# A change to a kernel

A Trainium2 kernel in Tile for eight cores. Each change is traced through the code before it is run; then its result is given, and at the end why.

## The inputs

From the reference program:

~~~python
kernel_name = 'mk_decoder_preln_d1_seqx_r4_4657a9'
~~~

The reference program's inputs, by name, type and shape, before any split over the cores:

~~~text
x: bfloat16 [8, 256, 512]
ctx_2048: bfloat16 [8, 256, 512]
L0_attn_in_proj_w: bfloat16 [10272, 512]
L0_attn_conv_w: bfloat16 [6144, 1, 4]
L0_attn_conv_b: bfloat16 [6144]
L0_attn_dt_bias: bfloat16 [32]
L0_attn_A_log: bfloat16 [32]
L0_attn_D: bfloat16 [32]
L0_attn_norm_w: bfloat16 [4096]
L0_attn_out_proj_w: bfloat16 [512, 4096]
L0_ffn_gate_up_proj: bfloat16 [4, 512, 1024]
L0_ffn_down_proj: bfloat16 [4, 512, 512]
~~~

## The kernel

This version passes the check below.

~~~python
import numpy as np
from contextlib import ExitStack
import concourse.bass as bass
import concourse.tile as tile
from concourse import mybir
from concourse.libnrt import ArmIdentity, logical_to_physical_core_id
from concourse.replica_groups import get_dma_mask_from_physical
ALL = ("core_a", "core_b", "hbm")
F32 = mybir.dt.float32
BF = mybir.dt.bfloat16
ACT = mybir.ActivationFunctionType
OP = mybir.AluOpType
AX = mybir.AxisListType
def input_shard_spec():
    return {"x": (ALL, None, None), "ctx_2048": (ALL, None, None)}
def _consts():
    ident = np.eye(128, dtype=np.float32)
    U = np.triu(np.ones((128, 128), np.float32))
    am = np.zeros((128, 128), np.float32)
    bm = np.zeros((128, 128), np.float32)
    for k in range(32):
        for i in range(4):
            am[96 + k, 4 * k + i] = 2.0 ** (30 * i)
            bm[96 + k, 4 * k + i] = -(2.0 ** (-14 - 30 * i))
        bm[96 + k, : 4 * k] = -(2.0**20)
    P = np.zeros((128, 128), np.float32)
    for tok in range(128):
        P[tok, (tok % 4) * 32 + tok // 4] = 1
    sel = np.zeros((128, 32), np.float32)
    for k in range(96):
        sel[k, k % 32] = 1
    bo = np.kron(np.eye(4), np.ones((32, 32))).astype(np.float32)
    mm = np.zeros((128, 4, 4), np.float32)
    for i in range(80):
        if i % 64 < 16:
            mm[i, (i % 64) // 4, i % 4] = 1
    return np.concatenate([ident, U, np.ones((128, 128), np.float32), bm, P, sel, bo, mm.reshape(128, 16), am], 1)
def kernel(tc, ins, outs):
    nc = tc.nc
    out = outs[0]
    x, ctx = ins["x"], ins["ctx_2048"]
    w_in, conv_w, conv_b = ins["L0_attn_in_proj_w"], ins["L0_attn_conv_w"], ins["L0_attn_conv_b"]
    w_out = ins["L0_attn_out_proj_w"]
    gup, dwn = ins["L0_ffn_gate_up_proj"], ins["L0_ffn_down_proj"]
    cnp = _consts()
    CW = cnp.shape[1]
    cd = nc.inline_tensor(cnp.astype(mybir.dt.np(BF)), name="kconst")
    V, S, G, T = nc.vector, nc.scalar, nc.gpsimd, nc.tensor
    with ExitStack() as st:
        cp = st.enter_context(tc.sbuf_pool(name="const", bufs=1))
        ps = st.enter_context(tc.psum_pool(name="ps", bufs=1))
        def bank(tag, bufs, shape, dt=F32, name=None):
            return ps.tile(shape, dt, name=name or tag, tag=tag, bufs=bufs)
        ET = mybir.EngineType
        st.enter_context(tc.manual_schedule(engines={ET.SP, ET.PE, ET.DVE, ET.Activation, ET.Pool}))
        def load_w(r0, R):
            w = wp.tile([128, 4, R], BF, name="w%d" % R, tag="w%d" % R, bufs=(1 if R == 32 else NW))
            nc.sync.dma_start_transpose(out=w[:], in_=w_in[r0 : r0 + R, :])
            return w
        NW = 8
        x_sb = cp.tile([128, 2, 512], BF, name="x_sb")
        S.dma_start(out=x_sb[:], in_=x[0].rearrange("(t p) e -> p t e", p=128))
        cst = cp.tile([128, CW], BF, name="cst")
        S.dma_start(out=cst[:], in_=cd[:, :])
        prm = cp.tile([48, 768], BF, name="prm")
        G.memset(prm[:, 640:768], 0.0)
        rows = cp.tile([128, 96], BF, name="rows")
        ctx_sb = cp.tile([128, 2, 512], BF, name="ctx_sb")
        cz = cp.tile([128, 8, 512], BF, name="cz")
        G.memset(cz[:], 0.0)
        wk = st.enter_context(tc.sbuf_pool(name="wk", bufs=1))
        wp = st.enter_context(tc.sbuf_pool(name="wst", bufs=1))
        wdt = load_w(10240, 32)
        nc.sync.dma_start(out=prm[:, 0:512], in_=conv_w.rearrange("(j p) o k -> j (p o k)", p=128))
        nc.sync.dma_start(out=prm[:, 512:640], in_=conv_b.rearrange("(j p) -> j p", p=128))
        nc.sync.dma_start(out=prm[0:32, 640:768], in_=ins["L0_attn_norm_w"].rearrange("(j p) -> j p", p=128))
        wbc = [load_w(8192, 512)]
        for i, n in enumerate(["L0_attn_dt_bias", "L0_attn_A_log", "L0_attn_D"]):
            nc.sync.dma_start(out=rows[:, 32 * i : 32 * i + 32], in_=ins[n][:].partition_broadcast(128))
        wbc += [load_w(8192 + 512 * i, 512) for i in range(1, 4)]
        wX, wZ, Wo = [], [], []
        for i in range(8):
            wX.append(load_w(4096 + 512 * i, 512))
            wZ.append(load_w(512 * i, 512))
            if i in (0, 2, 4, 7):
                j = min(i // 2, 3)
                wo = wp.tile([128, 8, 512], BF, name="wo", tag="wo", bufs=3)
                Wo.append(wo)
                nc.sync.dma_start_transpose(out=wo[:], in_=w_out[:, 1024 * j : 1024 * j + 1024])
            if i == 1:
                nc.sync.dma_start(out=ctx_sb[:], in_=ctx[0].rearrange("(t p) e -> p t e", p=128))
                for j in range(4):
                    nc.sync.dma_start(out=cz[32 * j : 32 * j + 32].rearrange("p (t j) e -> p t j e", t=2)[:, :, j, :],
                                      in_=ctx[0].rearrange("(t j p) e -> j p t e", t=2, j=4)[j])
        gu, dn = [], []
        for hf in range(2):
            for e in range(4):
                w = wp.tile([128, 4, 512], BF, name="wgu", tag="w512", bufs=NW)
                nc.sync.dma_start(out=w[:], in_=gup[e].rearrange("(k p) f -> p k f", p=128)[:, :, 512 * hf : 512 * hf + 512])
                gu.append(w)
        for q in range(2):
            w = wp.tile([128, 8, 512], BF, name="wo", tag="wo", bufs=3)
            for e in range(2):
                nc.sync.dma_start(out=w[:, 4 * e : 4 * e + 4, :], in_=dwn[2 * q + e].rearrange("(k p) f -> p k f", p=128))
                dn.append(w[:, 4 * e : 4 * e + 4, :])
        ident = cst[:, 0:128]
        Ub = cst[:, 128:384]
        ones_bf = cst[:, 256:384]
        bmask = cst[:, 384:512]
        perm = cst[:, 512:640]
        sel = cst[:, 640:672]
        bones = cst[:, 672:800]
        mm = cst[:, 800:816].rearrange("p (j m) -> p j m", j=4)
        amask = cst[:, 816:944]
        S.preload_act_table_set("natural_log_exp_and_others")
        mhalf = cp.tile([128, 2], F32, name="mhalf")
        V.memset(mhalf[:], -0.5)
        idf = cp.tile([128, 2, 128], F32, name="idf")
        wmt = cp.tile([128, 512], BF, name="wmt")
        V.memset(wmt[:], 0.001)
        xnT = cp.tile([128, 4, 256], BF, name="xnT")
        prT = cp.tile([128, 6, 48], F32, name="prT")
        ndt = cp.tile([128, 2, 32], F32, name="ndt")
        c96 = cp.tile([128, 384], BF, name="c96")
        selm = cp.tile([128, 32, 128], BF, name="selm")
        ctxT = cp.tile([128, 4, 8, 33], BF, name="ctxT")
        mxr = cp.tile([128, 16], BF, name="mxr")
        neg = cp.tile([16, 128], BF, name="neg")
        kmx = cp.tile([128, 2], F32, name="kmx")
        P = [cp.tile([128, 4, 512], BF, name="P%d" % i) for i in range(2)]
        rf = cp.tile([128, 96], F32, name="rf")
        x1 = [cp.tile([128, 512], F32, name="x1_%d" % t) for t in range(2)]
        qn = [cp.tile([128, 512], BF, name="qn%d" % t) for t in range(2)]
        flag = cp.tile([1, 2], mybir.dt.int32, name="flag")
        GE = (ET.PE, ET.DVE, ET.Activation)
        SC = float(1.0 / np.sqrt(np.float32(32.0)))
        pa = st.enter_context(tc.sbuf_pool(name="pa", bufs=1))
        BC = pa.tile([128, 16, 256], BF, name="BC")
        CBm = pa.tile([128, 8, 384], BF, name="CBm")
        P.append(BC[:, 0:8].rearrange("p (n a) b -> p n (a b)", n=4))
        P.append(selm[:, 0:16].rearrange("p (n a) b -> p n (a b)", n=4))
        def stats(src, mv, sp):
            stt = sp.tile([128, 6], F32, name="lnst", tag="lnst", bufs=2)
            V.bn_stats(stt[:], src)
            V.bn_aggr(mv, stt[:])
        def rsq(var, n, mul, eps, sp):
            tmp = sp.tile([128, n], F32, name="rst%d" % n, tag="rst%d" % n, bufs=2)
            rs = sp.tile([128, n], F32, name="rsv%d" % n, tag="rsv%d" % n, bufs=2)
            V.tensor_scalar(tmp[:], var, mul, eps, OP.mult, OP.add)
            G.tensor_tensor(rs[:], tmp[:], mhalf[:, 0:n], OP.pow)
            return rs
        def warm(n):
            d = bank("a", 3, [128, 512], name="warm")
            for _ in range(n):
                T.matmul(d[:], wmt[:, 0:128], wmt[:], start=True, stop=True)
        zps = []
        for i in range(4):
            zp = pa.tile([128, 2, 260], BF, name="zp%d" % i)
            G.memset(zp[:, :, 0:4], 0.0)
            zps.append(zp)
        xn = pa.tile([128, 2, 512], BF, name="xn")
        mv = pa.tile([128, 2, 2], F32, name="l1mv")
        for t in range(2):
            stats(x_sb[:, t, :], mv[:, t, :], pa)
        rs = rsq(mv[:, :, 1], 2, 1.0, 1e-5, pa)
        warm(6)
        Uf = pa.tile([128, 256], F32, name="Uf")
        V.tensor_copy(Uf[:], Ub)
        for t in range(2):
            V.tensor_scalar(xn[:, t, :], x_sb[:, t, :], mv[:, t, 0:1], rs[:, t : t + 1], OP.subtract, OP.mult)
        tpp = bank("b", 3, [128, 6, 48], BF)
        for k in range(4):
            T.transpose(tpp[:, k, :], prm[:, 0:512].rearrange("j (p k) -> j p k", k=4)[:, :, k], ident[0:48, 0:48])
        T.transpose(tpp[:, 4, :], prm[:, 512:640], ident[0:48, 0:48])
        T.transpose(tpp[:, 5, :], prm[:, 640:768], ident[0:48, 0:48])
        warm(5)
        for t in range(2):
            tp = bank("c", 2, [128, 4, 128], BF)
            for k in range(4):
                T.transpose(tp[:, k, :], xn[:, t, 128 * k : 128 * k + 128], ident)
            if t == 0:
                V.tensor_copy(xnT[:, :, 0:128], tp[:])
            else:
                V.tensor_copy(xnT[:, :, 128:256], tp[:])
        V.tensor_copy(prT[:], tpp[:])
        V.tensor_copy(rf[:], rows[:])
        f = lambda n, sh: pa.tile(sh, F32, name=n, bufs=1)
        eA = f("eA", [128, 32])
        S.activation(eA[:], rf[:, 32:64], ACT.Exp)
        def diag(blk, n):
            dg = pa.tile([128, n, 128], BF, name="dg", tag="dg%d" % n, bufs=4)
            G.affine_select(out=dg[:], in_=prT[:, 0:n, blk : blk + 1].to_broadcast([128, n, 128]),
                            compare_op=OP.is_equal, fill=0.0, base=0, pattern=[[0, n], [-1, 128]], channel_multiplier=1)
            return dg
        def mk_DI(g):
            d = pa.tile([128, 4, 128], BF, name="DIg", tag="DIg", bufs=L + 1)
            for i in range(4):
                h = 4 * g + i
                G.affine_select(out=d[:, i, :], in_=rf[:, 64 + h : 65 + h].to_broadcast([128, 128]),
                                compare_op=OP.is_equal, fill=0.0, base=0, pattern=[[-1, 128]], channel_multiplier=1)
            return d
        def mk_sel(q):
            G.tensor_copy(selm[0:96, 8 * q : 8 * q + 8], sel[0:96, 8 * q : 8 * q + 8, None].to_broadcast([96, 8, 128]))
            G.tensor_copy(selm[96:128, 8 * q : 8 * q + 8], amask[96:128, None, :].to_broadcast([32, 8, 128]))
        dps = bank("c", 2, [128, 2, 32])
        for t in range(2):
            for k in range(4):
                T.matmul(dps[:, t, :], xnT[:, k, 128 * t : 128 * t + 128], wdt[:, k, :], start=(k == 0), stop=(k == 3))
        v = f("v", [128, 2, 32])
        V.tensor_tensor(v[:], dps[:], rf[:, None, 0:32].to_broadcast([128, 2, 32]), OP.add)
        av_ = f("av", [128, 2, 32])
        V.scalar_tensor_tensor(av_[:], v[:], -1.0, v[:], OP.mult, OP.max)
        ev = f("ev", [128, 2, 32])
        S.activation(ev[:], av_[:], ACT.Exp, scale=-1.0)
        lg = f("lg1", [128, 2, 32])
        S.activation(lg[:], ev[:], ACT.Ln, bias=1.0)
        dt_f = f("dtf", [128, 2, 32])
        V.scalar_tensor_tensor(dt_f[:], v[:], 0.0, lg[:], OP.max, OP.add)
        dcl = f("dcl", [128, 2, 32])
        V.tensor_scalar(dcl[:], dt_f[:], 1e-37, None, OP.max)
        ldt = f("ldt", [128, 2, 32])
        S.activation(ldt[:], dcl[:], ACT.Ln)
        a3 = f("a3", [128, 2, 3, 32])
        for t in range(2):
            V.scalar_tensor_tensor(a3[:, t], dt_f[:, t : t + 1, :].to_broadcast([128, 3, 32]), -1.0,
                                   eA[:, None, :].to_broadcast([128, 3, 32]), OP.mult, OP.mult)
        def cums():
            cc = bank("c", 2, [128, 2, 32])
            T.matmul(cc[:, 0, :], Uf[:, 0:128], a3[:, 0, 0, :], start=True, stop=True)
            T.matmul(cc[:, 1, :], Uf[:, 0:128], a3[:, 1, 0, :], start=True, stop=False)
            T.matmul(cc[:, 1, :], Uf[:, 128:256], a3[:, 0, 0, :], start=False, stop=True)
            cr = bank("c", 2, [96, 256])
            a3m = a3[:].rearrange("p t r h -> p t (r h)")
            T.matmul(cr[:], a3m[:, 0, :], Uf[:], start=True, stop=False)
            T.matmul(cr[:, 128:256], a3m[:, 1, :], Uf[:, 0:128], start=False, stop=True)
            V.tensor_tensor(ndt[:], ldt[:], cc[:], OP.subtract)
            H = pa.tile([96, 256], BF, name="cH", bufs=1)
            V.tensor_copy(H[:], cr[:])
            R1 = pa.tile([96, 256], F32, name="cR1", bufs=1)
            V.tensor_tensor(R1[:], cr[:], H[:], OP.subtract)
            V.tensor_copy(c96[0:32, 0:256], H[0:32, :])
            M1 = pa.tile([96, 256], BF, name="cM1", bufs=1)
            V.tensor_copy(M1[:], R1[:])
            V.tensor_tensor(R1[:], R1[:], M1[:], OP.subtract)
            V.tensor_copy(c96[32:64, 0:256], M1[32:64, :])
            V.tensor_copy(c96[64:96, 0:256], R1[64:96, :])
            V.tensor_copy(c96[0:96, 256:384], c96[0:96, 128:256])
        L = 3
        zi = [0]
        def proj(w, pr):
            p = bank("a", 3, [128, 2, 256])
            for b in range(2):
                c0 = (2 * pr + b) * 128
                for k in range(4):
                    T.matmul(p[:, b, :], w[:, k, c0 : c0 + 128], xnT[:, k, :], start=(k == 0), stop=(k == 3))
            return p
        def zpad(p):
            zp = zps[zi[0] % 4]
            zi[0] += 1
            S.copy(zp[:, :, 4:260], p[:])
            return zp
        def dconv(zp, blk0):
            acc = pa.tile([128, 2, 256], BF, name="cacc", tag="cacc", bufs=2)
            for b in range(2):
                blk = blk0 + b
                V.tensor_scalar(acc[:, b, :], zp[:, b, 4:260], prT[:, 3, blk : blk + 1], prT[:, 4, blk : blk + 1], OP.mult, OP.add)
            for k in (2, 1, 0):
                for b in range(2):
                    blk = blk0 + b
                    V.scalar_tensor_tensor(acc[:, b, :], zp[:, b, k + 1 : k + 257], prT[:, k, blk : blk + 1], acc[:, b, :], OP.mult, OP.add)
            return acc
        def bc_pe(i, zp, dgs):
            cv = bank("b", 3, [128, 2, 256])
            for b in range(2):
                for k in range(4):
                    T.matmul(cv[:, b, :], dgs[b][:, k, :], zp[:, b, k + 1 : k + 257], start=(k == 0), stop=(k == 3))
            return cv
        def bc_pe_silu(i, cv):
            for b in range(2):
                blk = 2 * i + b
                S.activation(BC[:, blk, :], cv[:, b, :], ACT.Silu, bias=prT[:, 4, 32 + blk : 33 + blk])
        def x_pe(zp, dgs):
            cv = bank("b", 3, [128, 2, 2, 128], name="xcv")
            for b in range(2):
                for t in range(2):
                    for k in range(4):
                        T.matmul(cv[:, t, b, :], zp[:, b, 128 * t + k + 1 : 128 * t + k + 129], dgs[b][:, k, :], start=(k == 0), stop=False)
                    T.matmul(cv[:, t, b, :], ones_bf, dgs[b][:, 4, :], start=False, stop=True)
            return cv
        def x_tr(acc):
            cv = bank("b", 3, [128, 2, 2, 128], BF, name="xtr")
            for b in range(2):
                for t in range(2):
                    T.transpose(cv[:, t, b, :], acc[:, b, 128 * t : 128 * t + 128], ident)
            return cv
        Xs, zs, Ds, Es, ys, hs = {}, {}, {}, {}, {}, {}
        def bc_exp(g, t):
            h0 = 4 * g
            E = Es[g, t] = pa.tile([128, 4, 128 + 128 * t], BF, name="E%d" % t, tag="E%d" % t, bufs=2 + t)
            if t == 0:
                bc = bank("a", 3, [128, 4, 128])
                for i in range(4):
                    T.matmul(bc[:, i, :], selm[:, h0 + i, :], c96[:, 0:128], start=True, stop=True)
                for i in range(4):
                    S.activation(E[:, i, :], bc[:, i, :], ACT.Exp, bias=ndt[:, 0, h0 + i : h0 + i + 1])
                return
            for j in range(2):
                bc = bank("a", 3, [128, 2, 256])
                for i in range(2):
                    T.matmul(bc[:, i, :], selm[:, h0 + 2 * j + i, :], c96[:, 128:384], start=True, stop=True)
                for i in range(2):
                    h = h0 + 2 * j + i
                    for s in range(2):
                        S.activation(E[:, 2 * j + i, 128 * s : 128 * s + 128], bc[:, i, 128 * s : 128 * s + 128], ACT.Exp, bias=ndt[:, s, h : h + 1])
        def em_cb(g, j, eng):
            E, g0 = Es[g, 1], 4 * (g % 2) + 2 * j
            eng.tensor_tensor(E[:, 2 * j : 2 * j + 2, :], E[:, 2 * j : 2 * j + 2, :], CBm[:, g0 : g0 + 2, 128:384], OP.mult)
        def em_d(g):
            E = Es[g, 1]
            V.tensor_tensor(E[:, :, 128:256], E[:, :, 128:256], Ds[g][:], OP.add)
        def emul(g, t):
            E, g0 = Es[g, t], 4 * (g % 2)
            if t == 0:
                V.tensor_tensor(E[:], E[:], CBm[:, g0 : g0 + 4, 0:128], OP.mult)
                V.tensor_tensor(E[:], E[:], Ds[g][:], OP.add)
                return
            em_cb(g, 0, V)
            em_cb(g, 1, V)
            em_d(g)
        def y_mm(g, t):
            E = Es.pop((g, t))
            y = ys[g, t] = bank("b", 3, [128, 4, 128], name="y")
            for i in range(4):
                for s in range(t + 1):
                    T.matmul(y[:, i, :], Xs[g][:, s, i, :], E[:, i, 128 * s : 128 * s + 128], start=(s == 0), stop=(s == t))
        def gate(g, t, eng=None):
            hT = pa.tile([128, 4, 128], BF, name="hT", tag="hT", bufs=4)
            V.tensor_tensor(hT[:], ys.pop((g, t))[:], zs[g][:, :, 128 * t : 128 * t + 128], OP.mult)
            h2 = pa.tile([128, 4, 128], BF, name="h2", tag="h2", bufs=2)
            (eng or G).tensor_tensor(h2[:], hT[:], hT[:], OP.mult)
            hs[g, t] = (hT, h2)
        def outp(g, t, tag="c"):
            op = bank(tag, 2 if tag == "c" else 3, [128, 512], name="op")
            for i in range(4):
                T.matmul(op[:], hs[g, t][0][:, i, :], Wo[g // 2][:, (4 * g + i) % 8, :], start=(i == 0), stop=(i == 3))
            return op
        def sumsq(l):
            ss = bank("b", 3, [128, len(l)], name="ss")
            for n, (g, t) in enumerate(l):
                h2 = hs.pop((g, t))[1]
                for i in range(4):
                    T.matmul(ss[:, n : n + 1], h2[:, i, :], ones_bf[:, 0:1], start=(i == 0), stop=(i == 3))
            return rsq(ss[:], len(l), 1.0 / 512, 1e-6, pa)
        def acc_x1(g, t, op, rs):
            V.scalar_tensor_tensor(x1[t][:], op[:], rs, x_sb[:, t, :] if g == 0 else x1[t][:], OP.mult, OP.add)
        def cb_mm(g):
            cb = bank("c", 2, [128, 384], name="cb")
            T.matmul(cb[:, 0:256], BC[:, g, 0:128], BC[:, 8 + g, :], start=True, stop=True)
            T.matmul(cb[:, 256:384], BC[:, g, 128:256], BC[:, 8 + g, 128:256], start=True, stop=True)
            V.tensor_copy(CBm[:, g, :], cb[:])
        def mk_dgs(i):
            dgs[i] = [diag(32 + 2 * i, 4), diag(33 + 2 * i, 4)]
        dgs, zp, cv = {}, {}, {}
        mk_dgs(0)
        mk_dgs(2)
        zp[0] = zpad(proj(wbc[0], 0))
        zp[1] = zpad(proj(wbc[0], 1))
        a1 = dconv(zp[1], 34)
        cums()
        zp[2] = zpad(proj(wbc[1], 0))
        cv[0] = bc_pe(0, zp[0], dgs[0])
        bc_pe_silu(0, cv[0])
        mk_dgs(4)
        zp[3] = zpad(proj(wbc[1], 1))
        S.activation(BC[:, 2:4, :], a1[:], ACT.Silu)
        cv[2] = bc_pe(2, zp[2], dgs[2])
        bc_pe_silu(2, cv[2])
        a3_ = dconv(zp[3], 38)
        zp[4] = zpad(proj(wbc[2], 0))
        zp[5] = zpad(proj(wbc[2], 1))
        a5 = dconv(zp[5], 42)
        mk_dgs(6)
        cv[4] = bc_pe(4, zp[4], dgs[4])
        bc_pe_silu(4, cv[4])
        zp[6] = zpad(proj(wbc[3], 0))
        S.activation(BC[:, 6:8, :], a3_[:], ACT.Silu)
        mk_dgs(7)
        zp[7] = zpad(proj(wbc[3], 1))
        S.activation(BC[:, 10:12, :], a5[:], ACT.Silu)
        cb_mm(0)
        cb_mm(1)
        cv[6] = bc_pe(6, zp[6], dgs[6])
        bc_pe_silu(6, cv[6])
        xd = {0: [diag(0, 5), diag(1, 5)]}
        G.memset(c96[96:128, 128:256], 0.0)
        G.tensor_copy(c96[96:128, 0:128], bmask[96:128, :])
        G.tensor_copy(c96[96:128, 256:384], bmask[96:128, :])
        mk_sel(0)
        z0 = zpad(proj(wX[0], 0))
        cb_mm(2)
        cb_mm(3)
        cv[7] = bc_pe(7, zp[7], dgs[7])
        bc_pe_silu(7, cv[7])
        oks, ons, fst = {}, {}, {}
        def ln_s(src, key):
            m = wk.tile([128, 2], F32, name="lnmv", tag="lnmv", bufs=2)
            stats(src, m[:], wk)
            fst[key] = m
        def ln_a(key):
            m = fst[key]
            fst[key] = (m, rsq(m[:, 1:2], 1, 1.0, 1e-5, wk))
        def ln_b(src, dst, key):
            m, r = fst.pop(key)
            V.tensor_scalar(dst, src, m[:, 0:1], r[:], OP.subtract, OP.mult)
        k2s = {}
        def attn_ctx(t):
            tp = bank("b", 3, [128, 4, 128], BF)
            for k in range(4):
                T.transpose(tp[:, k, :], ctx_sb[:, t, 128 * k : 128 * k + 128], ident)
            V.tensor_copy(ctxT[:, :, 4 * t : 4 * t + 4, 0:32], tp[:].rearrange("p k (h c) -> p k h c", h=4))
            k2s[t] = pa.tile([128, 512], BF, name="k2", tag="k2", bufs=1)
            V.tensor_tensor(k2s[t][:], ctx_sb[:, t, :], ctx_sb[:, t, :], OP.mult)
        def attn_kb(t):
            kb = bank("b", 3, [128, 512], name="kb")
            T.matmul(kb[:], bones, k2s[t][:], start=True, stop=True)
            V.tensor_reduce(kmx[:, t : t + 1], kb[:], AX.X, OP.max)
        Ds[0] = mk_DI(0)
        for g in range(8):
            todo = [(g - lag, t) for t, lag in ((0, 1), (1, L)) if g - lag >= 0]
            Xs[g] = pa.tile([128, 2, 4, 128], BF, name="Xg", tag="Xg", bufs=L + 1)
            zs[g] = pa.tile([128, 4, 256], BF, name="zg", tag="zg", bufs=L + 1)
            if g > 0:
                z0 = zpad(proj(wX[g], 0))
            z1 = zpad(proj(wX[g], 1))
            if g == 0:
                cb_mm(4)
                cb_mm(5)
            acc = dconv(z1, 4 * g + 2)
            bc_exp(g, 0)
            if g + 1 - L >= 0:
                bc_exp(g + 1 - L, 1)
            for w in todo:
                y_mm(*w)
            cv0 = x_pe(z0, xd.pop(g))
            for w in todo:
                gate(*w)
            pz0 = proj(wZ[g], 0)
            S.activation(Xs[g][:, :, 0:2, :], cv0[:], ACT.Silu)
            S.activation(zs[g][:, 0:2, :], pz0[:], ACT.Silu)
            pz1 = proj(wZ[g], 1)
            if g < 7:
                S.activation(zs[g][:, 2:4, :], pz1[:], ACT.Silu)
            ops = []
            if todo:
                ops.append(outp(*todo[0]))
            cv1 = x_tr(acc)
            S.activation(Xs[g][:, :, 2:4, :], cv1[:], ACT.Silu)
            if g == 7:
                S.activation(zs[g][:, 2:4, :], pz1[:], ACT.Silu)
            if len(todo) > 1:
                ops.append(outp(*todo[1]))
            emul(g, 0)
            if g == 0:
                cb_mm(6)
                cb_mm(7)
            if g + 1 - L >= 0:
                emul(g + 1 - L, 1)
            for j in range(4 * g, 4 * g + 4):
                V.tensor_scalar(Wo[j // 8][:, j % 8, :], Wo[j // 8][:, j % 8, :], prT[:, 5, j : j + 1], None, OP.mult)
            if todo:
                rs = sumsq(todo)
                if g == 7:
                    last, todo = (ops, rs), ()
                for n, (gg, t) in enumerate(todo):
                    acc_x1(gg, t, ops[n], rs[:, n : n + 1])
            if g < 7:
                xd[g + 1] = [diag(4 * g + 4, 5), diag(4 * g + 5, 5)]
                Ds[g + 1] = mk_DI(g + 1)
            if g in (0, 2, 4):
                mk_sel(g // 2 + 1)
            if g == 1:
                V.memset(neg[:], -1.0)
                G.tensor_copy(idf[:, 0], ident)
                G.tensor_copy(idf[:, 1], perm)
                V.memset(ctxT[:, :, :, 32:33], 1.0)
            if g in (3, 5):
                attn_ctx((g - 3) // 2)
            if g in (4, 6):
                attn_kb((g - 4) // 2)
        TMAX = float(32.0 * 75.0 * 75.0)
        def q_sq(t):
            q2 = wk.tile([128, 512], BF, name="q2", tag="q2", bufs=1)
            G.tensor_tensor(q2[:], qn[t][:], qn[t][:], OP.mult)
            return q2
        def q_mm(t, q2, tag=("c", 2)):
            qb = bank(*tag, [128, 512], name="qb")
            T.matmul(qb[:], bones, q2[:], start=True, stop=True)
            return qb
        def q_bound(t, qb):
            qmx = wk.tile([128, 1], F32, name="qmx", tag="qmx", bufs=2)
            V.tensor_reduce(qmx[:], qb[:], AX.X, OP.max)
            oks[t] = wk.tile([128, 1], BF, name="ok", tag="ok", bufs=2)
            V.tensor_scalar(oks[t][:], qmx[:], kmx[:, t : t + 1], TMAX, OP.mult, OP.is_le)
        def q_flag(t):
            fl = bank("c", 2, [1, 1], name="fl")
            T.matmul(fl[:], oks[t][:], ones_bf[:, 0:1], start=True, stop=True)
            V.tensor_copy(flag[:, t : t + 1], fl[:])
        def guard(t):
            v = nc.values_load(flag[0:1, t : t + 1], engines=GE, min_val=0, max_val=128)
            with tc.If(v < 128, preferred_fallthrough_block=False):
                mz = row_max(t)
                for j in range(4):
                    logits(t, j, None, P[max(j, 2)], mz, ("c", 2))
                    if j < 3:
                        av(t, j, P[2], ("c", 2))
        def logits(t, j, ns=None, Pj=None, mz=None, tag=("a", 3)):
            Pj = P[j] if Pj is None else Pj
            for n in range(4) if ns is None else ns:
                lt = bank(*tag, [128, 512], name="lt")
                T.matmul(lt[:], cz[:, 4 * t + j, 128 * n : 128 * n + 128], qn[t][:], start=True, stop=mz is None)
                if mz is not None:
                    T.matmul(lt[:], neg[:], mz[:, j].rearrange("p a b -> p (a b)"), start=False, stop=True)
                S.activation(Pj[:, n, :], lt[:], ACT.Exp, scale=SC)
        def av(t, j, Pj=None, tag=("b", 3)):
            hh, Pj = 4 * t + j, P[j] if Pj is None else Pj
            if t not in ons:
                ons[t] = wk.tile([128, 4, 4, 32], BF, name="on", tag="on", bufs=2)
            ov = bank(*tag, [128, 4, 33], name="ov")
            for m in range(4):
                for n in range(4):
                    T.matmul(ov[:, m, :], Pj[:, n, 128 * m : 128 * m + 128], ctxT[:, n, hh, :], start=(n == 0), stop=(n == 3))
            rd = wk.tile([128, 4], F32, name="rd", tag="rd", bufs=2)
            V.reciprocal(rd[:], ov[:, :, 32])
            V.tensor_tensor(ons[t][:, :, j, :], ov[:, :, 0:32], rd[:, :, None].to_broadcast([128, 4, 32]), OP.mult)
        big = [wk.tile([128, 512], F32, name="big%d" % n) for n in range(2)]
        x1s = [xnT[:, 2 * n : 2 * n + 2, :].rearrange("p a b -> p (a b)") for n in range(2)]
        def x1_split():
            G.tensor_copy(x1s[0], x1[1][:])
            G.tensor_tensor(x1s[1], x1[1][:], x1s[0], OP.subtract)
        def fin_a(t):
            F["at", t] = bank("b", 3, [128, 4, 128], name="at")
            if t:
                for n, xs in enumerate(x1s):
                    T.matmul(F["at", t][:].rearrange("p a b -> p (a b)"), ident, xs, start=(n == 0), stop=False, skip_group_check=True)
        def fin_b(t):
            at = F["at", t]
            for m in range(4):
                T.matmul(at[:, m, :], ons[t][:, m].rearrange("p j c -> p (j c)"), ident, start=(t == 0), stop=True, skip_group_check=True)
            F["x2", t] = at[:].rearrange("p a b -> p (a b)")
            if t == 0:
                x2 = big[1]
                V.tensor_tensor(x2[:], F["x2", 0], x1[0][:], OP.add)
                F["x2", 0] = x2[:]
        def row_max(t):
            for j in range(4):
                for m in range(4):
                    lg = bank("c", 2, [128, 512], name="lgf")
                    T.matmul(lg[:], qn[t][:, 128 * m : 128 * m + 128], cz[:, 4 * t + j, :], start=True, stop=True)
                    V.tensor_reduce(mxr[:, 4 * j + m : 4 * j + m + 1], lg[:], AX.X, OP.max)
            mT = bank("c", 2, [16, 128], BF, name="mT")
            T.transpose(mT[:], mxr[:], ident)
            mz = CBm[0:16, 0:6].rearrange("p a b -> p (a b)")[:, 0:2048].rearrange("p (j a c) -> p j a c", j=4, c=128)
            for j in range(4):
                V.tensor_tensor(mz[:, j], mT[:, None, :].to_broadcast([16, 4, 128]),
                                mm[0:16, j, :, None].to_broadcast([16, 4, 128]), OP.mult)
            return mz
        F = {}
        def f_ln(t):
            m = wk.tile([128, 2], F32, name="lnmv", tag="lnmv", bufs=2)
            stats(F["x2", t], m[:], wk)
            F["xf", t] = wk.tile([128, 512], BF, name="xf", tag="xf", bufs=2)
            V.tensor_scalar(F["xf", t][:], F["x2", t], m[:, 0:1], None, OP.subtract)
            F["rs", t] = rsq(m[:, 1:2], 1, 1.0, 1e-5, wk)
        def f_x2b(t):
            F["x2b", t] = wk.tile([128, 512], BF, name="x2b", tag="x2b", bufs=2)
            (S.copy if t else G.tensor_copy)(F["x2b", t][:], F["x2", t])
        def f_tr(t):
            tp = bank("b", 3, [128, 4, 128], BF, name="tpx")
            for k in range(4):
                T.transpose(tp[:, k, :], F["xf", t][:, 128 * k : 128 * k + 128], perm)
            F["xfT", t] = wk.tile([128, 4, 128], BF, name="xfT", tag="xfT", bufs=2)
            V.tensor_copy(F["xfT", t][:], tp[:])
        def f_rs(t):
            rp = bank("b", 3, [128, 1], name="rp")
            T.matmul(rp[:], idf[:, 1], F["rs", t][:], start=True, stop=True)
            rr = F["rr", t] = wk.tile([128, 2], F32, name="rr", tag="rr", bufs=2)
            V.tensor_scalar(rr[:, 0:1], rp[:], 0.5, None, OP.mult)
            V.scalar_tensor_tensor(rr[:, 1:2], rr[:, 0:1], 2.0, rr[:, 0:1], OP.mult, OP.mult)
        def f_gu0(u, ks=range(4)):
            if 0 in ks:
                F["pg", 0, u] = bank("a" if u else "b", 3, [128, 512], name="pg")
            pg = F["pg", 0, u]
            for k in ks:
                for e in range(4):
                    T.matmul(pg[32 * e : 32 * e + 32, :], F["xfT", 0][:, k, 32 * e : 32 * e + 32], gu[4 * u + e][:, k, :],
                             start=(k == 0), stop=(k == 3), tile_position=(0, 32 * e))
        def f_th0():
            F["th", 0] = big[0]
            S.activation(F["th", 0][:], F["pg", 0, 0][:], ACT.Tanh, scale=F["rr", 0][:, 0:1])
        def f_act0a():
            th = F["th", 0]
            V.scalar_tensor_tensor(th[:], th[:], 1.0, F["pg", 0, 0][:], OP.add, OP.mult)
        def f_act0b(hf):
            F["it", 0, hf] = wk.tile([128, 256], BF, name="it", tag="it", bufs=4)
            V.scalar_tensor_tensor(F["it", 0, hf][:], F["th", 0][:, 256 * hf : 256 * hf + 256], F["rr", 0][:, 1:2],
                                   F["pg", 0, 1][:, 256 * hf : 256 * hf + 256], OP.mult, OP.mult)
        def f_gu(t, hf, u):
            pg = F["pg", t, hf, u] = bank(*(("a", 3) if u else ("c", 2)), [128, 256], name="pg")
            for k in range(4):
                for e in range(4):
                    T.matmul(pg[32 * e : 32 * e + 32, :], F["xfT", t][:, k, 32 * e : 32 * e + 32],
                             gu[4 * u + e][:, k, 256 * hf : 256 * hf + 256],
                             start=(k == 0), stop=(k == 3), tile_position=(0, 32 * e))
        def f_th(t, hf):
            th = F["th", t, hf] = wk.tile([128, 256], F32, name="th", tag="th", bufs=2)
            S.activation(th[:], F["pg", t, hf, 0][:], ACT.Tanh, scale=F["rr", t][:, 0:1])
        def f_act_a(t, hf):
            th = F["th", t, hf]
            V.scalar_tensor_tensor(th[:], th[:], 1.0, F["pg", t, hf, 0][:], OP.add, OP.mult)
        def f_act_b(t, hf):
            it = F["it", t, hf] = wk.tile([128, 256], BF, name="it", tag="it", bufs=4)
            V.scalar_tensor_tensor(it[:], F["th", t, hf][:], F["rr", t][:, 1:2], F["pg", t, hf, 1][:], OP.mult, OP.mult)
        def f_tr2(t, hf):
            tp = bank("b", 3, [128, 2, 128], BF, name="tpi")
            for k in range(2):
                T.transpose(tp[:, k, :], F["it", t, hf][:, 128 * k : 128 * k + 128], ident)
            F["iT", t, hf] = wk.tile([128, 2, 128], BF, name="iT", tag="iT", bufs=4)
            S.copy(F["iT", t, hf][:], tp[:])
        def f_dn(t, hf):
            if hf == 0:
                F["o", t] = bank("b", 3, [128, 512], name="o")
                T.matmul(F["o", t][:], perm, F["x2b", t][:], start=True, stop=False, skip_group_check=True)
            o = F["o", t]
            for k in range(2):
                for e in range(4):
                    T.matmul(o[32 * e : 32 * e + 32, :], F["iT", t, hf][:, k, 32 * e : 32 * e + 32], dn[e][:, 2 * hf + k, :],
                             start=False, stop=(hf == 1 and k == 1), skip_group_check=True, tile_position=(0, 32 * e))
            if hf == 1:
                (S.copy if t else V.tensor_copy)(mine[t][:], o[:])
        mine = [wk.tile([128, 512], BF, name="mine%d" % t) for t in range(2)]
        GR = [[(0, 2, 4, 6), (1, 3, 5, 7)]] * 2
        eb = [[None], [wk.tile([128, len(l), 512], BF, name="eb1%d" % i) for i, l in enumerate(GR[1])]]
        def gather(t):
            s0 = len(GR[0]) * t
            for arm in tc.SwitchCoreId(engines=[ET.Pool, ET.SP, ET.Activation][: 2 + t], n=128):
                rank = arm.logical % 8
                base = arm.logical - rank
                dst = logical_to_physical_core_id(base, arm.node_id_4)
                to = ArmIdentity(dst, n=128).pa
                mask = lambda r: get_dma_mask_from_physical(logical_to_physical_core_id(base + r, arm.node_id_4), dst)
                i = [rank in l for l in GR[t]].index(True)
                c.remote_dma(eb[t][i][:, GR[t][i].index(rank), :], mine[t][:], remote_sem=c.sems[s0 + i], pid=to.pnc, routing_id=to.rid,
                             dma_engine_mask=mask(rank))
                if rank == 0:
                    for i, l in enumerate(GR[t]):
                        c.wait_inc(c.sems[s0 + i], sum(bin(mask(r)).count("1") for r in l), acquire=[eb[t][i][:] if t else eb[t][i]])
                        o = out[l[0] : l[-1] + 1 : max(l[1] - l[0], 1), 128 * t : 128 * t + 128].rearrange("r (g e) h -> e g r h", e=4)
                        for e in range(4):
                            eng = nc.sync if t == 0 or e % 2 == 0 else nc.scalar
                            eng.dma_start(out=o[e], in_=eb[t][i][32 * e : 32 * e + 32])
        def acc_ap(op, rs, n):
            o = big[n]
            S.activation(o[:], op[:], ACT.Copy, scale=rs)
            G.tensor_tensor(x1[1][:], x1[1][:], o[:], OP.add)
        (op60, op41), rs = last
        y_mm(7, 0)
        bc_exp(6, 1)
        y_mm(5, 1)
        gate(7, 0)
        acc_x1(6, 0, op60, rs[:, 0:1])
        gate(5, 1, V)
        op70 = outp(7, 0, "b")
        rs70 = sumsq([(7, 0)])
        bc_exp(7, 1)
        em_cb(6, 0, V)
        em_cb(6, 1, G)
        op51 = outp(5, 1)
        acc_x1(7, 0, op70, rs70[:])
        ln_s(x1[0][:], 0)
        ln_a(0)
        rs51 = sumsq([(5, 1)])
        acc_ap(op41, rs[:, 1:2], 0)
        em_d(6)
        em_cb(7, 0, V)
        ln_b(x1[0][:], qn[0][:], 0)
        em_cb(7, 1, V)
        em_d(7)
        acc_ap(op51, rs51[:], 1)
        y_mm(6, 1)
        gate(6, 1, V)
        logits(0, 0, (0, 1, 2))
        y_mm(7, 1)
        logits(0, 0, (3,))
        logits(0, 1, (0,))
        op61 = outp(6, 1)
        gate(7, 1, V)
        q2 = q_sq(0)
        logits(0, 1, (1,))
        rs61 = sumsq([(6, 1)])
        logits(0, 1, (2,))
        op71 = outp(7, 1)
        acc_x1(6, 1, op61, rs61[:])
        logits(0, 1, (3,))
        rs71 = sumsq([(7, 1)])
        qb = q_mm(0, q2, ("b", 3))
        logits(0, 2, (0, 1))
        acc_x1(7, 1, op71, rs71[:])
        logits(0, 2, (2,))
        ln_s(x1[1][:], 1)
        ln_a(1)
        q_bound(0, qb)
        av(0, 0)
        logits(0, 2, (3,))
        logits(0, 3, (0, 1))
        ln_b(x1[1][:], qn[1][:], 1)
        q2 = q_sq(1)
        av(0, 1)
        logits(0, 3, (2, 3))
        q_flag(0)
        x1_split()
        av(0, 2)
        logits(1, 0, (0, 1, 2))
        guard(0)
        av(0, 3)
        logits(1, 0, (3,))
        logits(1, 1, (0, 1))
        fin_a(0)
        fin_b(0)
        f_ln(0)
        logits(1, 1, (2,))
        av(1, 0)
        logits(1, 1, (3,))
        logits(1, 2, (0,))
        f_x2b(0)
        e0 = wp.tile([128, 8, 512], BF, name="wo", tag="wo", bufs=3)
        eb[0] = [e0[:, 0:4], e0[:, 4:8]]
        c = st.enter_context(tc.collective(replica_groups=[list(range(8))], shared_outs=[e0[:]] + [e[:] for e in eb[1]], sems=4))
        qb = q_mm(1, q2)
        fin_a(1)
        logits(1, 2, (1, 2))
        f_tr(0)
        av(1, 1)
        q_bound(1, qb)
        logits(1, 2, (3,))
        logits(1, 3, (0, 1))
        f_rs(0)
        f_gu0(0, (0, 1))
        logits(1, 3, (2,))
        av(1, 2)
        q_flag(1)
        logits(1, 3, (3,))
        f_gu0(0, (2, 3))
        guard(1)
        av(1, 3)
        f_th0()
        f_gu0(1, (0, 1))
        fin_b(1)
        f_gu0(1, (2, 3))
        f_act0a()
        f_ln(1)
        f_act0b(0)
        f_x2b(1)
        warm(2)
        f_tr(1)
        f_act0b(1)
        f_rs(1)
        f_tr2(0, 0)
        f_gu(1, 0, 0)
        f_tr2(0, 1)
        f_gu(1, 0, 1)
        f_th(1, 0)
        f_act_a(1, 0)
        f_dn(0, 0)
        f_act_b(1, 0)
        f_dn(0, 1)
        gather(0)
        f_gu(1, 1, 0)
        f_gu(1, 1, 1)
        f_th(1, 1)
        f_act_a(1, 1)
        f_tr2(1, 0)
        f_act_b(1, 1)
        f_dn(1, 0)
        f_tr2(1, 1)
        f_dn(1, 1)
        gather(1)
~~~

## The check

Each version is built for the chip and then run in the instruction-level simulator with its race detector on. The run must end, and the outputs must be finite and agree with the reference within bounds. A version can fail by a data race, a semaphore race, a deadlock, NaN or inf, wrong values, a read of memory that it has not written, or a refusal by the build. The simulator fills memory that was never written with NaN and refuses most reads of bytes that still belong to an earlier tile. Tile gives a tile its slot at its first write; tiles of one tag take their slots in the order in which the code first writes them, while other ready work may be reordered; a deadlock over slots is found when the kernel is built.

## Change 1, to the kernel above

~~~diff
--- before.py
+++ after.py
@@ -287,6 +287,21 @@
                         T.matmul(cv[:, t, b, :], zp[:, b, 128 * t + k + 1 : 128 * t + k + 129], dgs[b][:, k, :], start=(k == 0), stop=False)
                     T.matmul(cv[:, t, b, :], ones_bf, dgs[b][:, 4, :], start=False, stop=True)
             return cv
+        def gconv(zp, blk):
+            acc = pa.tile([128, 256], BF, name="gacc", tag="gacc", bufs=2)
+            G.tensor_scalar(acc[:], zp[:, 0, 4:260], prT[:, 3, blk : blk + 1], prT[:, 4, blk : blk + 1], OP.mult, OP.add)
+            for k in (2, 1, 0):
+                G.scalar_tensor_tensor(acc[:], zp[:, 0, k + 1 : k + 257], prT[:, k, blk : blk + 1], acc[:], OP.mult, OP.add)
+            return acc
+        def x_mix(zp, acc, dg):
+            cv = bank("b", 3, [128, 2, 2, 128], name="xcv")
+            for t in range(2):
+                for k in range(4):
+                    T.matmul(cv[:, t, 1, :], zp[:, 1, 128 * t + k + 1 : 128 * t + k + 129], dg[:, k, :], start=(k == 0), stop=False)
+                T.matmul(cv[:, t, 1, :], ones_bf, dg[:, 4, :], start=False, stop=True)
+            for t in range(2):
+                T.matmul(cv[:, t, 0, :], acc[:, 128 * t : 128 * t + 128], ident, start=True, stop=True)
+            return cv
         def x_tr(acc):
             cv = bank("b", 3, [128, 2, 2, 128], BF, name="xtr")
             for b in range(2):
@@ -391,12 +406,13 @@
         cb_mm(1)
         cv[6] = bc_pe(6, zp[6], dgs[6])
         bc_pe_silu(6, cv[6])
-        xd = {0: [diag(0, 5), diag(1, 5)]}
+        xd = {0: diag(1, 5)}
         G.memset(c96[96:128, 128:256], 0.0)
         G.tensor_copy(c96[96:128, 0:128], bmask[96:128, :])
         G.tensor_copy(c96[96:128, 256:384], bmask[96:128, :])
         mk_sel(0)
         z0 = zpad(proj(wX[0], 0))
+        ga = gconv(z0, 0)
         cb_mm(2)
         cb_mm(3)
         cv[7] = bc_pe(7, zp[7], dgs[7])
@@ -431,6 +447,7 @@
             zs[g] = pa.tile([128, 4, 256], BF, name="zg", tag="zg", bufs=L + 1)
             if g > 0:
                 z0 = zpad(proj(wX[g], 0))
+                ga = gconv(z0, 4 * g)
             z1 = zpad(proj(wX[g], 1))
             if g == 0:
                 cb_mm(4)
@@ -441,10 +458,10 @@
                 bc_exp(g + 1 - L, 1)
             for w in todo:
                 y_mm(*w)
-            cv0 = x_pe(z0, xd.pop(g))
             for w in todo:
                 gate(*w)
             pz0 = proj(wZ[g], 0)
+            cv0 = x_mix(z0, ga, xd.pop(g))
             S.activation(Xs[g][:, :, 0:2, :], cv0[:], ACT.Silu)
             S.activation(zs[g][:, 0:2, :], pz0[:], ACT.Silu)
             pz1 = proj(wZ[g], 1)
@@ -474,7 +491,7 @@
                 for n, (gg, t) in enumerate(todo):
                     acc_x1(gg, t, ops[n], rs[:, n : n + 1])
             if g < 7:
-                xd[g + 1] = [diag(4 * g + 4, 5), diag(4 * g + 5, 5)]
+                xd[g + 1] = diag(4 * g + 5, 5)
                 Ds[g + 1] = mk_DI(g + 1)
             if g in (0, 2, 4):
                 mk_sel(g // 2 + 1)
~~~

### Trace

1. Hunks in order.
 - Hunk 1 adds `gconv`: Pool instructions, tag "gacc", `bufs=2`, [128, 256] BF in `pa`. It also adds `x_mix`: PSUM tag "b", F32 [128,2,2,128], taking a single `dg`.
 - Hunk 2 makes `xd[0]` one tile, `diag(1, 5)`, and adds `ga = gconv(z0, 0)` after the first `zpad`.
 - Hunk 3 adds `ga = gconv(z0, 4 * g)` for g > 0.
 - Hunk 4 removes `x_pe` from before the gates and puts `x_mix` after `pz0`.
 - Hunk 5 makes `xd[g + 1] = diag(4 * g + 5, 5)`.

2. Does the arithmetic of `gconv` match the block it replaces? The old b=0 path used `diag(4g, 5)`: taps k=0..3 against `zp[:, 0, k+1 ...]`, then `prT[:, 4, 4g]` through the ones matmul. `gconv` starts with `zp[:, 0, 4:260]` times `prT[:, 3, blk]` plus `prT[:, 4, blk]`. That is tap 3 at offset 4, plus the bias. Then k=2 reads 3:259, k=1 reads 2:258 and k=0 reads 1:257. `blk` is 0 for g=0, 12 for g=3 and 28 for g=7. These are the same taps, the same bias and the same channel block.

3. Does the b=1 half keep its weights? `xd[0]` is `diag(1, 5)`. At the end of trip g the new tile is block 4g+5 = 4(g+1)+1, so trip 1 holds 5 and trip 7 holds 29. `x_mix` applies it to `zp[:, 1, ...]`, the second half of `proj(wX[g], 0)`. `x_pe` is no longer called, so nothing indexes the tile as a list. `dg[:, k, :]` is a legal slice of [128, 5, 128].

4. Orientation of the identity matmul: `T.matmul(cv[:, t, 0, :], acc[:, 128t..], ident)` gives acc.T @ I, which is tokens on partitions and channels along the free dimension. The old product with `dgs[b][:, k, :]` as moving operand had the same orientation. Both operands are BF and the output is F32, so the datatypes agree. `Xs[g][:, :, 0:2, :]` reads `cv0[:]` as (t, b, channel), unchanged.

5. Accumulation bits: `cv` is 2*2*128*4 = 2048 bytes, one bank. The groups run in sequence: (t0,b1), (t1,b1), (t0,b0), (t1,b0). Each finishes before the next `start=True`. That start clears bits over the bank but not data, as the Trainium skill's PSUM page says, and no finished group is added to later. All 512 columns are written before `Silu` reads them.

6. PSUM slots of tag "b", three in all. In a middle trip, g=4, `todo` is (3,0),(1,1). Two `y` tiles are written, then read by the two gates on DVE. `cv0` now comes after those gates, so the pressure is lower than before. Then come `cv1` and `ss`, with `cv0` released by ACT. At g=0 `todo` is empty, leaving just `cv0` and `cv1`. Tag "a": `pz0` is now written before `cv0` is read, and `pz1` after. The `bc_exp` banks of that trip are released by exps that stand earlier on ACT. At most `pz0` and `pz1` are held at once, out of three. At g=7, `pz1` waits for the Silu after `cv1`, and no further "a" tile is needed before it.

7. Can the queues form a cycle? Every listed engine follows code order. Pool at g: `gconv` waits for `zpad` on ACT, which waits for `proj` on PE, all earlier. Then the h2 multiply waits for DVE's hT. PE's `x_mix` waits for Pool's `gconv`, which precedes the h2 multiplies. ACT's `Silu` waits for `x_mix`. Every wait points backwards in code. For g=0, `gconv` follows `mk_sel(0)` on Pool, and neither depends on later PE work. No cycle appears.

8. Slots of "gacc": trip 0 takes one, trip 1 the other, and trip 2 needs trip 0's, last read by `x_mix` at g=0. That read is earlier in code, so it closes.

9. The `zps` ring: `zi` is 8 for the first `z0`, so `zps[0]`; z1 is `zps[1]`; trip 1 takes 2 and 3; trip 2 takes 0 again. `gconv` and `x_mix` of trip 0 read `zps[0]` before trip 2's `zpad` in code. Tile's access tracking makes that overwrite wait, now also on Pool. Columns 0:4 come from the initial memset, and 4:260 from `S.copy`, so all of 1:260 is written.

10. Pool after Pool: the in-place `acc` chain reads what the preceding Pool instruction wrote. The Trainium skill's GPSIMD page warns about partitions written by a different core. Here each core reads its own sixteen partitions, and Tile tracks the dependency as well. In-place elementwise access has the same start and step, so no shifted overlap exists.

11. Operand legality: `zp`, `acc` and `prT` are all in SBUF, so Pool touches no PSUM. The two pointer scalars of `tensor_scalar` share F32. Is `scalar_tensor_tensor` with a pointer scalar accepted on Pool? For compute, the printed kernel uses Pool only for memset, copy, `tensor_tensor` and `affine_select`. The Trainium skill does not say whether this form is refused. It stays an open risk.

12. Space, per partition in bytes, small tiles rounded to 32: `cp` about 47584; `wp` 256 + 32768 + 24576 = 57600; `pa` about 73760 (Xg and zg 16384, BC 8192, CBm 6144, E 8192, dg and DIg 13312, the rest smaller); `wk` about 30208, including 8192 for `eb1`. The sum is 209152. Growth is 2 * 512 = 1024, giving 210176. Against about 208 KiB, about 2,600 remain. "dg5" keeps `bufs=4`, so nothing is returned. It fits, though narrowly.

13. Precision: the new half rounds to BF after each tap. `dconv` does this already for other blocks, feeding the same Silu, and the added error is of bf16 size. The bounds should hold.

14. Weighing: the mapping, banks, rings and queue order all close. The riskiest new access is PE's read of `acc`, ordered after Pool's last `scalar_tensor_tensor` by Tile's tracking of the "gacc" tile. What remains is a build refusal of the Pool instruction, or of the narrow space. The forecast is a pass, with H as the main alternative.

Verdict before the run: it passes the check (chance of passing: 70 in 100).

### Result

The version was refused by the build.

~~~text
ValueError: I-535: Engine Pool is invalid for TensorScalarPtr instruction. Must be DVE. A scalar_tensor_tensor runs only on the Vector engine (DVE), and the compiler refuses the program. Use nc.vector.scalar_tensor_tensor
~~~

## Trying a fix

Step 11 left this open, and I-535 settles it: the TensorScalarPtr on Pool is the `G.scalar_tensor_tensor` in `gconv`, the only one printed. Pool needs a separate multiply and add; `Uf`, last read in `cums()`, holds the F32 product without new space.

~~~diff
--- before.py
+++ after.py
@@ -292,5 +292,6 @@
             G.tensor_scalar(acc[:], zp[:, 0, 4:260], prT[:, 3, blk : blk + 1], prT[:, 4, blk : blk + 1], OP.mult, OP.add)
             for k in (2, 1, 0):
-                G.scalar_tensor_tensor(acc[:], zp[:, 0, k + 1 : k + 257], prT[:, k, blk : blk + 1], acc[:], OP.mult, OP.add)
+                G.tensor_tensor(Uf[:], zp[:, 0, k + 1 : k + 257], prT[:, k, blk : blk + 1].to_broadcast([128, 256]), OP.mult)
+                G.tensor_tensor(acc[:], acc[:], Uf[:], OP.add)
             return acc
         def x_mix(zp, acc, dg):
~~~

Both replacements are `tensor_tensor` on SBUF, a form Pool already runs with mixed F32 and BF inputs. The product stays F32, so rounding per tap is unchanged. The first write of `Uf` waits for matmuls in `cums()`, earlier in code, so no cycle arises. Space stays at the trace's 210176 of about 212,800 bytes. Remaining risks are the pointer-scalar `G.tensor_scalar` before the loop, which the message does not name, and a hidden second fault. A pass is likely. Chance of passing: 82 in 100.

The patched version passed the check.

The pass confirms that Pool takes the split multiply and add, and `G.tensor_scalar` with its two pointer scalars; the patched version was not run on a chip. The patch cures the fault for the check. It gives up only the fused form: 24 instructions become 48. "The first write of `Uf`" is false: that is `V.tensor_copy(Uf[:], Ub)`; the first write in `gconv` was meant. Issuing the taps from `V`, as the message advises, would also meet the rule, but would take them off Pool.

## Why change 1 failed

The deciding rule comes from the message: a `scalar_tensor_tensor` belongs to the Vector engine, whatever its operands. Values, PSUM slots and queue order play no part, because the refusal goes by engine and instruction. Before the change `dconv` used the same form, but as `V.scalar_tensor_tensor`, and block b=0 went through `x_pe` on PE; that protected these taps.

On a chip. The build refuses this version, so no program exists and nothing reaches a chip.

The trace in hindsight. Step 11 asked the right question of `scalar_tensor_tensor` and left it as an open risk; it did not ask it of `G.tensor_scalar`, which was as new on Pool and which the build accepts. Step 14 named a build refusal as what remained, yet forecast a pass at 70 in 100, so the risk weighed too little.

The printed code gave a hint, not proof: every `scalar_tensor_tensor` before the change is issued from `V`, even where Pool carries neighbouring work. `acc_ap`, which builds a scaled add from an ACT copy and `G.tensor_tensor`, adds nothing to the hint: its `op` lies in PSUM, which Pool cannot read in any case.

Step 14 named the narrow space that step 12 counted as a second risk. The patched version keeps the same "gacc" tag, 2 * 512 = 1024 bytes, adds no tile, and builds, so that risk is closed. Steps 2 to 5 on taps, blocks and accumulation also fit the pass of the patched version, which keeps them.

To carry over. When a change moves elementwise work to Pool, check for each instruction form that Pool accepts it. A fused `scalar_tensor_tensor` is refused there by the build, and a form never issued from Pool in the passing code should weigh heavily in the forecast, though its absence alone does not show that it is refused.
